# A change to a kernel

A Trainium2 kernel in Tile for eight cores. Each change is traced through the code before it is run; then its result is given, and at the end why.

## The inputs

From the reference program:

~~~python
kernel_name = 'mk_seq_postln_d1_jaxref_r2_a62a91'
~~~

The reference program's inputs, by name, type and shape, before any split over the cores:

~~~text
L0_attn_x: bfloat16 [4, 2048, 512]
L0_attn_fwd_log_real: bfloat16 [128]
L0_attn_fwd_imag: bfloat16 [128]
L0_attn_fwd_B_real: bfloat16 [128, 512]
L0_attn_fwd_B_imag: bfloat16 [128, 512]
L0_attn_fwd_C_real: bfloat16 [512, 128]
L0_attn_fwd_C_imag: bfloat16 [512, 128]
L0_attn_fwd_D: bfloat16 [512]
L0_attn_fwd_log_Delta: bfloat16 [128]
L0_attn_bwd_log_real: bfloat16 [128]
L0_attn_bwd_imag: bfloat16 [128]
L0_attn_bwd_B_real: bfloat16 [128, 512]
L0_attn_bwd_B_imag: bfloat16 [128, 512]
L0_attn_bwd_C_real: bfloat16 [512, 128]
L0_attn_bwd_C_imag: bfloat16 [512, 128]
L0_attn_bwd_D: bfloat16 [512]
L0_attn_bwd_log_Delta: bfloat16 [128]
L0_ffn_weight: bfloat16 [512, 512]
~~~

## The kernel

This version passes the check below.

~~~python
import math
from concourse import bass, mybir
from concourse.libnrt import PhysicalAddress, get_dma_mask_from_physical, logical_to_physical_core_id
BF = mybir.dt.bfloat16
F32 = mybir.dt.float32
I32 = mybir.dt.int32
ACTF = mybir.ActivationFunctionType
ALU = mybir.AluOpType
ENG = mybir.EngineType
H = 512
P = 128
ROWS = 1024
M = ROWS // 2
NCH = 8
CP = M // NCH
TWO_PI = 6.2831850
PI = 3.1415925
RND = 12582912.0
def input_shard_spec():
    return {"L0_attn_x": (("core_a", "core_b"), "hbm", None)}
def _popcount(mask):
    return bin(mask).count("1")
def kernel(tc, ins, outs):
    nc = tc.nc
    out = outs[0][:, :, :]
    x = ins["L0_attn_x"][:, :, :]
    V, S, G, T = nc.vector, nc.scalar, nc.gpsimd, nc.tensor
    dirs = ("fwd", "bwd")
    with (
        tc.sbuf_pool(name="const", bufs=1) as cp,
        tc.sbuf_pool(name="work", bufs=3) as wp,
        tc.psum_pool(name="psg", bufs=3) as pg,
        tc.psum_pool(name="psy", bufs=4) as py,
        tc.psum_pool(name="pss", bufs=1) as pss,
    ):
        def const(shape, dt, name):
            return cp.tile(shape, dt, name=name)
        def small(name, n=2):
            return const([P, n], F32, name)
        halfV = V.partition_id() & 1
        halfT = T.partition_id() & 1
        warm = const([P, H], BF, "warm")
        V.memset(warm[:], 0.0)
        dummy = small("dummy", 1)
        S.activation(out=dummy[:], in_=warm[:, 0:1], func=ACTF.Exp)
        prm = const([P, 3, 3], BF, "prm")
        xr = [const([P, H], BF, f"xr{c}") for c in range(NCH)]
        braw = const([P, 2, 2, H], BF, "braw")
        craw = const([P, 2, 2, 4, P], BF, "craw")
        draw = const([P, 3, 4], BF, "draw")
        wr = const([P, 4, H], BF, "wr")
        col = lambda ap: ap.rearrange("(p o) -> p o", o=1)
        par_names = ("log_Delta", "log_real", "imag")
        for i, eng in ((0, S), (1, nc.sync), (2, S)):
            for d in range(2):
                eng.dma_start(out=prm[:, i, d:d + 1], in_=col(ins[f"L0_attn_{dirs[d]}_{par_names[i]}"][:]))
        halfS = nc.sync.partition_id() & 1
        for c in range(NCH):
            src = halfS * (NCH - 1 - 2 * c) + c
            nc.sync.dma_start(out=xr[c][:], in_=x[0, bass.ds(src * P, P), :])
        for d in range(2):
            for i, part in enumerate(("real", "imag")):
                nc.sync.dma_start(out=braw[:, d, i, :], in_=ins[f"L0_attn_{dirs[d]}_B_{part}"][:, :])
        nc.sync.dma_start(out=wr[:], in_=ins["L0_ffn_weight"][:, :].rearrange("(c p) i -> p c i", p=P))
        for d in range(2):
            for i, part in enumerate(("real", "imag")):
                nc.sync.dma_start(
                    out=craw[:, d, i, :, :],
                    in_=ins[f"L0_attn_{dirs[d]}_C_{part}"][:, :].rearrange("(c p) s -> p c s", p=P),
                )
        for d in range(2):
            with nc.allow_non_contiguous_dma(reason="512 values, one per partition and column"):
                nc.sync.dma_start(out=draw[:, d, :], in_=ins[f"L0_attn_{dirs[d]}_D"][:].rearrange("(c p) -> p c", p=P))
        ident = const([P, 2, P], BF, "ident")
        G.memset(ident[:], 1.0)
        G.affine_select(out=ident[:, 0, :], in_=ident[:, 0, :], pattern=[[-1, P]], compare_op=ALU.is_equal,
                        fill=0.0, base=0, channel_multiplier=1)
        G.affine_select(out=ident[:, 1, :], in_=ident[:, 1, :], pattern=[[1, P]], compare_op=ALU.is_equal,
                        fill=0.0, base=-(P - 1), channel_multiplier=1)
        eye = ident[:, 0, :]
        neye = const([P, P], BF, "neye")
        G.tensor_scalar(out=neye[:], in0=eye, scalar1=-1.0, scalar2=None, op0=ALU.mult)
        tI = const([P, 2, M + 1], F32, "tI")
        G.iota(tI[:, 0, :], pattern=[[2, M + 1]], base=0, channel_multiplier=0, allow_small_or_imprecise_dtypes=True)
        G.iota(tI[:, 1, :], pattern=[[-2, M + 1]], base=2 * M, channel_multiplier=0, allow_small_or_imprecise_dtypes=True)
        ones_f = const([P, P], F32, "ones_f")
        V.memset(ones_f[:], 1.0)
        ones_b = const([P, 1], BF, "ones_b")
        V.memset(ones_b[:], 1.0 / H)
        pi_c = const([P, 1], F32, "pi_c")
        V.memset(pi_c[:], PI / 2)
        mhalf = const([P, 1], F32, "mhalf")
        V.memset(mhalf[:], -0.5)
        jneg = const([P, P], BF, "jneg")
        V.memset(jneg[:], -1.0 / H)
        ms_cm = tc.manual_schedule(engines={ENG.PE, ENG.Activation, ENG.DVE, ENG.Pool, ENG.SP})
        ms_cm.__enter__()
        halfG = G.partition_id() & 1
        wps = pss.tile([P, H], F32, tag="s", name="wps")
        for _ in range(10):
            T.matmul(wps[:], lhsT=warm[:, 0:P], rhs=warm[:], start=True, stop=True)
        flip = const([P, P], BF, "flip")
        V.tensor_copy(out=flip[:], in_=ident[:, bass.ds(halfV, 1), :].rearrange("p o c -> p (o c)"))
        sel = const([P, 3, 2], F32, "sel")
        for i in range(3):
            V.tensor_copy(out=prm[:, i, 2:3], in_=prm[:, i, 0:1])
            V.tensor_copy(out=sel[:, i, :], in_=prm[:, i, bass.ds(halfV, 2)])
        im = sel[:, 2, :]
        da = const([P, 2, 2], F32, "da")
        dl, a = da[:, 0, :], da[:, 1, :]
        S.activation(out=dl, in_=sel[:, 0, :], func=ACTF.Exp)
        S.activation(out=a, in_=sel[:, 1, :], func=ACTF.Exp)
        f, f0, f1 = small("f"), small("f0"), small("f1")
        adl, r, r2 = small("adl"), small("r"), small("r2")
        phs, tr = small("phs", 2), small("tr", 4)
        mag, q1, q2, tiny = small("mag"), small("q1"), small("q2"), small("tiny")
        sre, sim, den, rden, q3 = small("sre"), small("sim"), small("den"), small("rden"), small("q3")
        V.tensor_tensor(out=adl[:], in0=a, in1=dl, op=ALU.mult)
        V.scalar_tensor_tensor(out=f[:], in0=im, scalar=1.0 / (2 * math.pi), in1=dl, op0=ALU.mult, op1=ALU.mult)
        V.tensor_tensor(out=mag[:], in0=a, in1=a, op=ALU.mult)
        S.activation(out=r[:], in_=adl[:], func=ACTF.Exp, scale=-1.0)
        V.tensor_scalar(out=f1[:], in0=f[:], scalar1=RND, scalar2=RND, op0=ALU.add, op1=ALU.subtract)
        V.tensor_tensor(out=q1[:], in0=im, in1=im, op=ALU.mult)
        V.tensor_tensor(out=f0[:], in0=f[:], in1=f1[:], op=ALU.subtract)
        S.activation(out=tr[:, 0:2], in_=f0[:], func=ACTF.Sin, scale=TWO_PI)
        ph = const([P, 2, 2, M + 1], F32, "ph")
        tab = const([P, 2, 3, M + 1], BF, "tab")
        def phases(d):
            G.tensor_scalar(out=ph[:, d, 0, :], in0=tI[:, d, :], scalar1=f0[:, d:d + 1], scalar2=0.0, op0=ALU.mult, op1=ALU.add)
            G.tensor_scalar(out=ph[:, d, 1, :], in0=ph[:, d, 0, :], scalar1=1.0, scalar2=RND, op0=ALU.mult, op1=ALU.add)
            G.tensor_scalar(out=ph[:, d, 1, :], in0=ph[:, d, 1, :], scalar1=-RND, scalar2=1.0, op0=ALU.add, op1=ALU.mult)
            G.tensor_tensor(out=ph[:, d, 0, :], in0=ph[:, d, 0, :], in1=ph[:, d, 1, :], op=ALU.subtract)
        phases(0)
        V.tensor_tensor(out=mag[:], in0=mag[:], in1=q1[:], op=ALU.add)
        V.scalar_tensor_tensor(out=phs[:], in0=f0[:], scalar=-1.0, in1=f0[:], op0=ALU.mult, op1=ALU.max)
        S.activation(out=tr[:, 2:4], in_=phs[:], func=ACTF.Sin, scale=-TWO_PI, bias=pi_c[:])
        V.tensor_scalar(out=tiny[:], in0=mag[:], scalar1=1e-12, scalar2=None, op0=ALU.is_lt)
        V.tensor_tensor(out=r2[:], in0=r[:], in1=r[:], op=ALU.mult)
        V.scalar_tensor_tensor(out=q1[:], in0=a, scalar=1e-6, in1=tiny[:], op0=ALU.add, op1=ALU.mult)
        V.tensor_tensor(out=q2[:], in0=im, in1=tiny[:], op=ALU.mult)
        V.tensor_tensor(out=sre[:], in0=q1[:], in1=a, op=ALU.subtract)
        V.tensor_tensor(out=sim[:], in0=q2[:], in1=im, op=ALU.subtract)
        V.tensor_tensor(out=den[:], in0=sre[:], in1=sre[:], op=ALU.mult)
        V.tensor_tensor(out=q3[:], in0=sim[:], in1=sim[:], op=ALU.mult)
        V.tensor_tensor(out=den[:], in0=den[:], in1=q3[:], op=ALU.add)
        V.reciprocal(out=rden[:], in_=den[:])
        V.tensor_tensor(out=sre[:], in0=sre[:], in1=rden[:], op=ALU.mult)
        V.tensor_tensor(out=sim[:], in0=sim[:], in1=rden[:], op=ALU.mult)
        lre, lim = small("lre"), small("lim")
        cf = const([P, 2, 2], F32, "cf")
        u1, u2, u3, u4 = small("u1"), small("u2"), small("u3"), small("u4")
        V.tensor_tensor(out=lre[:], in0=r[:], in1=tr[:, 2:4], op=ALU.mult)
        V.tensor_tensor(out=lim[:], in0=r[:], in1=tr[:, 0:2], op=ALU.mult)
        V.scalar_tensor_tensor(out=u1[:], in0=lre[:], scalar=-1.0, in1=sre[:], op0=ALU.add, op1=ALU.mult)
        V.scalar_tensor_tensor(out=u3[:], in0=lre[:], scalar=-1.0, in1=sim[:], op0=ALU.add, op1=ALU.mult)
        V.tensor_tensor(out=u2[:], in0=lim[:], in1=sim[:], op=ALU.mult)
        V.tensor_tensor(out=u4[:], in0=lim[:], in1=sre[:], op=ALU.mult)
        V.tensor_tensor(out=cf[:, 0, :], in0=u1[:], in1=u2[:], op=ALU.subtract)
        V.tensor_tensor(out=cf[:, 1, :], in0=u3[:], in1=u4[:], op=ALU.add)
        rb = [const([P, 2, 2, P], BF, f"rb{d}") for d in range(2)]
        def diags(d, e):
            for (i, j, c) in ((0, 0, 0), (0, 1, 1), (1, 0, 1), (1, 1, 0)):
                e.tensor_scalar(out=rb[d][:, i, j, :], in0=neye[:] if (i, j) == (1, 0) else eye, scalar1=cf[:, c, d:d + 1],
                                scalar2=1.0, op0=ALU.mult, op1=ALU.mult)
        diags(0, V)
        xT = const([P, 4, ROWS], BF, "xT")
        xT2 = xT[:].rearrange("p k (m two) -> p k two m", two=2)
        for i in range(4):
            pt = py.tile([P, 4, 2, P], BF, tag="y", name="pt")
            for s_ in range(2):
                for k in range(4):
                    T.transpose(pt[:, k, s_, :], xr[2 * i + s_][:, k * P:(k + 1) * P], flip[:])
            (V.tensor_copy if i > 1 else S.copy)(out=xT[:, :, i * 256:(i + 1) * 256], in_=pt[:].rearrange("p k s c -> p k (s c)"))
        for _ in range(6):
            T.matmul(wps[:], lhsT=warm[:, 0:P], rhs=warm[:], start=True, stop=True)
        WB = [const([P, 4, 2, P], BF, f"WB{d}") for d in range(2)]
        def weights_b(d, e0, e1):
            slot = halfT if d == 0 else 1 - halfT
            for kk, e in ((0, e0), (2, e1)):
                pb = pg.tile([P, 2, 2, P], F32, tag="g", name="pb")
                for k in (kk, kk + 1):
                    for i in range(2):
                        T.matmul(pb[:, k - kk, :, :].rearrange("p a b -> p (a b)"),
                                 lhsT=braw[:, bass.ds(slot, 1), i, k * P:(k + 1) * P].rearrange("p o c -> p (o c)"),
                                 rhs=rb[d][:, i, :, :].rearrange("p a b -> p (a b)"), start=(i == 0), stop=(i == 1))
                (S.copy if e is S else V.tensor_copy)(out=WB[d][:, kk:kk + 2, :, :], in_=pb[:])
        z = const([P, 2, 2, M + 1], BF, "z")
        HM = M // 2
        zin = const([P, 2, 2, M], BF, "zin")
        vv = const([P, 2, 2, M], BF, "vv")
        def project_skipped(d, lo, n):
            ms = slice(lo, lo + n)
            pv = py.tile([P, 2, n], F32, tag="y", name="pv")
            for c in range(2):
                for k in range(4):
                    T.matmul(pv[:, c, :], lhsT=WB[d][:, k, 1 - c, :], rhs=xT2[:, k, d, ms], start=(k == 0), stop=(k == 3))
            S.copy(out=vv[:, d, :, ms], in_=pv[:])
        def project(d, lo, n):
            ms = slice(lo, lo + n)
            pu = py.tile([P, 2, n], F32, tag="y", name="pu")
            for c in range(2):
                for k in range(4):
                    T.matmul(pu[:, c, :], lhsT=WB[d][:, k, c, :], rhs=xT2[:, k, 1 - d, ms], start=(k == 0), stop=False)
                T.matmul(pu[:, c, :], lhsT=dL[d][:, 0, :], rhs=vv[:, d, 1 - c, ms], start=False, stop=False)
                T.matmul(pu[:, c, :], lhsT=dL[d][:, 2 - c, :], rhs=vv[:, d, c, ms], start=False, stop=True)
            uv = wp.tile([P, 2, n], BF, tag="uv", name="uv", bufs=4)
            S.copy(out=uv[:], in_=pu[:])
            return uv
        def rotate(d, lo, n, uv):
            off = lo + (1 if d == 0 else 0)
            ts_ = slice(off, off + n)
            t1 = wp.tile([P, 2, n], BF, tag="t1", name="t1")
            t2 = wp.tile([P, 2, n], BF, tag="t2", name="t2")
            V.tensor_tensor(out=t1[:], in0=tab[:, d, 1:3, ts_], in1=uv[:, 0:1, :].to_broadcast([P, 2, n]), op=ALU.mult)
            V.tensor_tensor(out=t2[:], in0=tab[:, d, 0:2, ts_], in1=uv[:, 1:2, :].to_broadcast([P, 2, n]), op=ALU.mult)
            V.tensor_tensor(out=zin[:, d, :, lo:lo + n], in0=t1[:], in1=t2[:], op=ALU.add)
        def table_cos(d, e):
            if e is S:
                S.activation(out=ph[:, d, 1, :], in_=ph[:, d, 0, :], func=ACTF.Abs)
            else:
                V.scalar_tensor_tensor(out=ph[:, d, 1, :], in0=ph[:, d, 0, :], scalar=-1.0, in1=ph[:, d, 0, :], op0=ALU.mult, op1=ALU.max)
            S.activation(out=tab[:, d, 1, :], in_=ph[:, d, 1, :], func=ACTF.Sin, scale=-TWO_PI, bias=pi_c[:])
        def table_sin(d):
            S.activation(out=tab[:, d, 0, :], in_=ph[:, d, 0, :], func=ACTF.Sin, scale=TWO_PI)
        def table_nsin(d):
            V.tensor_scalar(out=tab[:, d, 2, :], in0=tab[:, d, 0, :], scalar1=-1.0, scalar2=None, op0=ALU.mult)
        CT = [const([P, 2, H], BF, f"CT{d}") for d in range(2)]
        dL = [const([P, 3, P], BF, f"dL{d}") for d in range(2)]
        dD = [const([P, 4, P], BF, f"dD{d}") for d in range(2)]
        drf = const([P, 2, 4], F32, "drf")
        def diag_d(d):
            for k in range(4):
                G.tensor_scalar(out=dD[d][:, k, :], in0=eye, scalar1=drf[:, d, k:k + 1], scalar2=1.0, op0=ALU.mult, op1=ALU.mult)
        def diag_l(d):
            for j_, (c, src) in enumerate(((lre, eye), (lim, eye), (lim, neye[:]))):
                G.tensor_scalar(out=dL[d][:, j_, :], in0=src, scalar1=c[:, d:d + 1], scalar2=1.0, op0=ALU.mult, op1=ALU.mult)
        diag_l(0)
        weights_b(0, V, S)
        table_sin(0)
        table_cos(0, V)
        phases(1)
        table_nsin(0)
        project_skipped(0, 0, HM)
        uvA0 = project(0, 0, HM)
        asum = small("asum", 1)
        wv = wr[:].rearrange("p a b -> p (a b)")
        V.tensor_reduce(out=asum[:], in_=wv, op=ALU.add, axis=mybir.AxisListType.X, apply_absolute_value=True)
        diags(1, G)
        diag_l(1)
        project_skipped(0, HM, HM)
        pa_ = pss.tile([P, 1], F32, tag="s", name="pa_")
        T.matmul(pa_[:], lhsT=ones_f[:], rhs=asum[:], start=True, stop=True)
        uvA1 = project(0, HM, HM)
        table_sin(1)
        wsum = small("wsum", 1)
        wsc, nwsc, thr, nthr = small("wsc", 1), small("nwsc", 1), small("thr", 1), small("nthr", 1)
        S.copy(out=wsum[:], in_=pa_[:])
        G.tensor_scalar(out=wsc[:], in0=wsum[:], scalar1=1.0 / (H * H), scalar2=1e-5, op0=ALU.mult, op1=ALU.max)
        G.tensor_scalar(out=thr[:], in0=wsc[:], scalar1=0.5, scalar2=1.0, op0=ALU.mult, op1=ALU.mult)
        G.tensor_scalar(out=nthr[:], in0=wsc[:], scalar1=-0.5, scalar2=1.0, op0=ALU.mult, op1=ALU.mult)
        G.tensor_scalar(out=nwsc[:], in0=wsc[:], scalar1=-1.0, scalar2=1.0, op0=ALU.mult, op1=ALU.mult)
        G.tensor_copy(out=draw[:, 2, :], in_=draw[:, 0, :])
        G.tensor_copy(out=drf[:], in_=draw[:, bass.ds(halfG, 2), :])
        diag_d(0)
        diag_d(1)
        def scan_a(hh):
            for c in range(2):
                V.tensor_tensor_scan(out=z[:, 0, c, 1 + hh * HM:1 + (hh + 1) * HM], data0=r2[:, 0:1].to_broadcast([P, HM]),
                                     data1=zin[:, 0, c, hh * HM:(hh + 1) * HM],
                                     initial=0.0 if hh == 0 else z[:, 0, c, HM:HM + 1], op0=ALU.mult, op1=ALU.add)
        QM = M // 4
        tn = const([P, 4, H], BF, "tn")
        tp = const([P, 4, H], BF, "tp")
        M2 = const([P, 4, H], BF, "M2")
        mrow = const([P, H], BF, "mrow")
        cmean = small("cmean", 4)
        rotate(0, 0, HM, uvA0)
        scan_a(0)
        weights_b(1, S, S)
        def output_weights(d):
            slot = halfT if d == 0 else 1 - halfT
            pc = pg.tile([P, 2, H], BF, tag="g", name="pc")
            for i in range(2):
                for k in range(4):
                    T.transpose(pc[:, i, k * P:(k + 1) * P],
                                craw[:, bass.ds(slot, 1), i, k, :].rearrange("p o c -> p (o c)"), eye)
            S.copy(out=CT[d][:, 0, :], in_=pc[:, 0, :])
            S.activation(out=CT[d][:, 1, :], in_=pc[:, 1, :], func=ACTF.Copy, scale=-1.0)
        table_cos(1, S)
        project_skipped(1, 3 * QM, QM)
        uvB = project(1, 3 * QM, QM)
        S.activation(out=dummy[:], in_=warm[:, 0:1], func=ACTF.Gelu)
        output_weights(0)
        output_weights(1)
        rotate(0, HM, HM, uvA1)
        scan_a(1)
        cs = const([P, 2], BF, "cs")
        cr = const([P, 2], BF, "cr")
        e1, e2 = small("e1"), small("e2")
        V.tensor_tensor(out=e1[:], in0=tab[:, 0, 0:2, M], in1=z[:, 0, 0, M:M + 1].to_broadcast([P, 2]), op=ALU.mult)
        V.tensor_tensor(out=e2[:], in0=tab[:, 0, 1:3, M], in1=z[:, 0, 1, M:M + 1].to_broadcast([P, 2]), op=ALU.mult)
        V.tensor_tensor(out=cs[:], in0=e1[:], in1=e2[:], op=ALU.add)
        recv = [const([P, 7, H], BF, f"recv{c}") for c in range(NCH)]
        mine = [const([P, H], BF, f"mine{c}") for c in range(NCH)]
        cc_cm = tc.collective(replica_groups=[list(range(8))], shared_outs=[cr[:]] + [t[:] for t in recv], sems=NCH + 1)
        cc = cc_cm.__enter__()
        def place(arm):
            rank = arm.logical % 8
            base = arm.logical - rank
            return rank, base
        for arm in tc.SwitchCoreId([ENG.Pool], n=128):
            rank, base = place(arm)
            peer = logical_to_physical_core_id(base + (rank ^ 1), arm.node_id_4, trn_type="TRN2")
            mask = get_dma_mask_from_physical(int(arm) % 128, peer)
            pa = PhysicalAddress.from_phys(peer, node_id=arm.node_id_4)
            cc.remote_dma(cr[:], cs[:], remote_sem=cc.sems[NCH], pid=pa.pnc, routing_id=pa.rid, dma_engine_mask=mask)
            cc.wait_inc(cc.sems[NCH], _popcount(mask), acquire=[cr[:]])
        table_nsin(1)
        V.tensor_scalar(out=tp[:], in0=wr[:], scalar1=thr[:], scalar2=wsc[:], op0=ALU.is_gt, op1=ALU.mult)
        V.tensor_scalar(out=tn[:], in0=wr[:], scalar1=nthr[:], scalar2=nwsc[:], op0=ALU.is_lt, op1=ALU.mult)
        rotate(1, 3 * QM, QM, uvB)
        pn = pss.tile([P, 4], F32, tag="s", name="pn")
        for i in range(4):
            for n, t_ in enumerate((tp, tn)):
                for o in range(4):
                    T.matmul(pn[:, i:i + 1], lhsT=t_[:, o, i * P:(i + 1) * P], rhs=ones_b[:], start=(n == 0 and o == 0), stop=(n == 1 and o == 3))
        V.tensor_scalar(out=cmean[:], in0=pn[:], scalar1=-1.0, scalar2=-1.0 / H, op0=ALU.mult, op1=ALU.add)
        def ffn_block(i):
            pm = pg.tile([P, 4, P], F32, tag="g", name="pm")
            for o in range(4):
                for n, t_ in enumerate((tp, tn)):
                    T.matmul(pm[:, o, :], lhsT=t_[:, o, i * P:(i + 1) * P], rhs=eye, start=(n == 0), stop=(n == 1 and o != i))
                if o == i:
                    T.matmul(pm[:, o, :], lhsT=eye, rhs=eye, start=False, stop=True)
            src = pm[:].rearrange("p a b -> p (a b)")
            if i % 2:
                V.tensor_scalar(out=M2[:, i, :], in0=src, scalar1=cmean[:, i:i + 1], scalar2=None, op0=ALU.add)
            else:
                S.activation(out=M2[:, i, :], in_=src, func=ACTF.Identity, bias=cmean[:, i:i + 1])
        def center_rows():
            pr = pg.tile([P, H], F32, tag="g", name="pr")
            for i in range(4):
                T.matmul(pr[:], lhsT=jneg[:], rhs=M2[:, i, :], start=(i == 0), stop=(i == 3))
            S.copy(out=mrow[:], in_=pr[:])
        def center_apply(i):
            V.tensor_tensor(out=M2[:, i, :], in0=M2[:, i, :], in1=mrow[:], op=ALU.add)
        G.memset(z[:, 0, :, 0:1], 0.0)
        V.tensor_copy(out=z[:, 1, ::-1, M], in_=cr[:])
        XO = CP + 2
        W1 = CP + 1
        xc, g0, s1, st2, pq, ps, sm, px = {}, {}, {}, {}, {}, {}, {}, {}
        def states(i):
            lo, hi = i * CP, (i + 1) * CP
            xc[i] = wp.tile([P, 2, 2, 2 * CP + 6], BF, tag="xc", name="xc", bufs=4)
            t3 = wp.tile([P, 2, 2, W1], BF, tag="t3", name="t3")
            t4 = wp.tile([P, 2, 2, W1], BF, tag="t4", name="t4")
            js = slice(lo, hi + 1)
            def scan(c):
                init = cr[:, 1 - c:2 - c] if i == NCH - 1 else z[:, 1, c, hi:hi + 1]
                V.tensor_tensor_scan(out=z[:, 1, c, lo:hi][:, ::-1], data0=r2[:, 1:2].to_broadcast([P, CP]),
                                     data1=zin[:, 1, c, lo:hi][:, ::-1], initial=init, op0=ALU.mult, op1=ALU.add)
            return [
                lambda: scan(0),
                lambda: scan(1),
                lambda: V.tensor_tensor(out=t3[:], in0=tab[:, :, 0:2, js], in1=z[:, :, 0:1, js].to_broadcast([P, 2, 2, W1]), op=ALU.mult),
                lambda: V.tensor_tensor(out=t4[:], in0=tab[:, :, 1:3, js], in1=z[:, :, 1:2, js].to_broadcast([P, 2, 2, W1]), op=ALU.mult),
                lambda: V.tensor_tensor(out=xc[i][:, :, :, XO:XO + W1], in0=t3[:], in1=t4[:], op=ALU.add),
            ]
        def half_steps(i):
            ms = slice(i * CP, (i + 1) * CP)
            px[i] = pg.tile([P, 2, 2, CP], F32, tag="g", name="px")
            for d in range(2):
                prev = XO + (0 if d == 0 else 1)
                for c in range(2):
                    o = px[i][:, d, c, :]
                    T.matmul(o, lhsT=dL[d][:, 0, :], rhs=xc[i][:, d, c, prev:prev + CP], start=True, stop=False)
                    T.matmul(o, lhsT=dL[d][:, 1 + c, :], rhs=xc[i][:, d, 1 - c, prev:prev + CP], start=False, stop=True)
        def half_steps_out(i):
            V.tensor_tensor(out=xc[i][:, :, :, 0:CP], in0=px[i][:], in1=vv[:, :, :, i * CP:(i + 1) * CP], op=ALU.add)
        yps = {}
        def outputs(i, d, hcs=range(4)):
            ms = slice(i * CP, (i + 1) * CP)
            own = XO + (1 if d == 0 else 0)
            if hcs[0] == 0:
                yps[d] = py.tile([P, 4, P], F32, tag="y", name="yp")
            yv = yps[d][:].rearrange("p k (m two) -> p k two m", two=2)
            for hc in hcs:
                hs = slice(hc * P, (hc + 1) * P)
                T.matmul(yv[:, hc, :, :], lhsT=dD[d][:, hc, :], rhs=xT2[:, hc, :, ms], start=True, stop=False)
                for j in range(2):
                    mv_ = xc[i][:, d, 1 - j, 0:2 * own].rearrange("p (two c) -> p two c", two=2)[:, :, 0:CP]
                    if d == 1:
                        mv_ = mv_[:, ::-1, :]
                    T.matmul(yv[:, hc, :, :], lhsT=CT[d][:, j, hs], rhs=mv_, start=False, stop=(j == 1))
            if hcs[-1] == 3:
                gt = wp.tile([P, 4, P], BF, tag=f"g{d}", name="gt")
                S.activation(out=gt[:], in_=yps[d][:], func=ACTF.Gelu)
                g0[i, d] = gt
        def sum_a(i):
            s1[i] = wp.tile([P, 4, P], BF, tag="s1", name="s1")
            G.tensor_tensor(out=s1[i][:], in0=g0[i, 0][:], in1=xT[:, :, i * P:(i + 1) * P], op=ALU.add)
        def sum_b(i):
            st2[i] = wp.tile([P, 2, 4, P], BF, tag="st2", name="st2")
            V.tensor_tensor(out=st2[i][:, 0, :, :], in0=s1[i][:], in1=g0[i, 1][:], op=ALU.add)
            V.tensor_tensor(out=st2[i][:, 1, :, ::-1], in0=s1[i][:], in1=g0[i, 1][:], op=ALU.add)
        def squares(i):
            sq = wp.tile([P, 4, P], BF, tag="sq", name="sq")
            v = st2[i][:, bass.ds(halfG, 1), :, :].rearrange("p o k c -> p (o k) c")
            G.tensor_tensor(out=sq[:], in0=v, in1=v, op=ALU.mult)
            return sq
        stk = lambda i, k: st2[i][:, bass.ds(halfT, 1), k, :].rearrange("p o c -> p (o c)")
        def ffn(i):
            pq[i] = pg.tile([P, H], F32, tag="g", name="pq")
            for k in range(4):
                T.matmul(pq[i][:], lhsT=stk(i, k), rhs=M2[:, k, :], start=(k == 0), stop=(k == 3))
            sm[i] = wp.tile([P, 8], F32, tag="sm", name="sm")
            qs = wp.tile([P, H], BF, tag="qs", name="qs")
            S.activation(out=qs[:], in_=pq[i][:], func=ACTF.Square, accum_out=sm[i][:, 6:7])
        def sums(i, sq):
            ps[i] = pss.tile([P, 2], F32, tag="s", name="ps")
            for k in range(4):
                T.matmul(ps[i][:, 0:1], lhsT=stk(i, k), rhs=ones_b[:], start=(k == 0), stop=(k == 3))
            for k in range(4):
                T.matmul(ps[i][:, 1:2], lhsT=sq[:, k, :], rhs=ones_b[:], start=(k == 0), stop=(k == 3))
        def norm(i):
            c_ = lambda j: sm[i][:, j:j + 1]
            return [
                lambda: V.tensor_copy(out=sm[i][:, 0:2], in_=ps[i][:]),
                lambda: V.tensor_scalar(out=c_(7), in0=c_(6), scalar1=1.0 / H, scalar2=1e-10, op0=ALU.mult, op1=ALU.add),
                lambda: V.scalar_tensor_tensor(out=c_(2), in0=c_(0), scalar=-1.0, in1=c_(0), op0=ALU.mult, op1=ALU.mult),
                lambda: V.tensor_scalar(out=c_(3), in0=c_(1), scalar1=c_(2), scalar2=1e-5, op0=ALU.add, op1=ALU.mult),
                lambda: V.tensor_tensor(out=c_(3), in0=c_(3), in1=c_(7), op=ALU.add),
                lambda: G.tensor_tensor(out=c_(4), in0=c_(3), in1=mhalf[:], op=ALU.pow),
            ]
        def run(*lists):
            for k in range(max(len(l) for l in lists)):
                for l in lists:
                    if k < len(l):
                        l[k]()
        def finish(i):
            S.activation(out=mine[i][:], in_=pq[i][:], func=ACTF.Copy, scale=sm[i][:, 4:5])
        ov = out.flatten().rearrange("(r c p f) -> c p r f", r=8, c=NCH, p=P)
        def gather(c):
            for arm in tc.SwitchCoreId([ENG.Pool, ENG.SP], n=128):
                rank, base = place(arm)
                phys = lambda r_: logical_to_physical_core_id(base + r_, arm.node_id_4, trn_type="TRN2")
                root = phys(0)
                if rank == 0:
                    tot = sum(_popcount(get_dma_mask_from_physical(phys(r_), root)) for r_ in range(1, 8))
                    cc.wait_inc(cc.sems[c], tot, acquire=[recv[c][:]])
                    nc.sync.dma_start(out=ov[c][:, 0, :], in_=mine[c][:])
                    nc.sync.dma_start(out=ov[c][:, 2::2, :], in_=recv[c][:, 1::2, :])
                    nc.sync.dma_start(out=ov[NCH - 1 - c][:, 1::2, :], in_=recv[c][:, 0::2, :])
                else:
                    mask = get_dma_mask_from_physical(int(arm) % 128, root)
                    pa = PhysicalAddress.from_phys(root, node_id=arm.node_id_4)
                    cc.remote_dma(recv[c][:, rank - 1, :], mine[c][:], remote_sem=cc.sems[c],
                                  pid=pa.pnc, routing_id=pa.rid, dma_engine_mask=mask)
        order = list(reversed(range(NCH)))
        run(states(order[0]))
        ffn_block(0)
        ffn_block(1)
        half_steps(order[0])
        half_steps_out(order[0])
        outputs(order[0], 0)
        sum_a(order[0])
        ffn_block(2)
        outputs(order[0], 1)
        ffn_block(3)
        run(states(order[1]))
        half_steps(order[1])
        half_steps_out(order[1])
        center_rows()
        sum_b(order[0])
        for i in range(4):
            center_apply(i)
        sq = {}
        uvq = {}
        project_skipped(1, 2 * QM, QM)
        uvq[2] = project(1, 2 * QM, QM)
        rotate(1, 2 * QM, QM, uvq[2])
        run(states(order[2]))
        for n in range(1, NCH + 1):
            i = order[n] if n < NCH else None
            prv = order[n - 1]
            if i is not None:
                outputs(i, 0)
            if n > 1:
                sum_b(prv)
            if n + 1 < NCH:
                half_steps(order[n + 1])
                half_steps_out(order[n + 1])
            sq[prv] = squares(prv)
            if i is not None:
                outputs(i, 1, [0, 1])
                sum_a(i)
            ffn(prv)
            if i is not None:
                outputs(i, 1, [2, 3])
            work = []
            if n in (2, 4):
                q = 2 - n // 2
                rotate(1, q * QM, QM, uvq[q])
            if n > 1:
                work.append(norm(order[n - 2]))
            if n + 2 < NCH:
                work.append(states(order[n + 2]))
            if work:
                run(*work)
            if n > 1:
                finish(order[n - 2])
            sums(prv, sq[prv])
            if n in (1, 3):
                q = 1 - n // 2
                project_skipped(1, q * QM, QM)
                uvq[q] = project(1, q * QM, QM)
            if n > 1:
                gather(order[n - 2])
        last = order[-1]
        run(norm(last))
        finish(last)
        gather(last)
        cc_cm.__exit__(None, None, None)
        ms_cm.__exit__(None, None, None)
~~~

## The check

Each version is built for the chip and then run in the instruction-level simulator with its race detector on. The run must end, and the outputs must be finite and agree with the reference within bounds. A version can fail by a data race, a semaphore race, a deadlock, NaN or inf, wrong values, a read of memory that it has not written, or a refusal by the build. The simulator fills memory that was never written with NaN and refuses most reads of bytes that still belong to an earlier tile. Tile gives a tile its slot at its first write; tiles of one tag take their slots in the order in which the code first writes them, while other ready work may be reordered; a deadlock over slots is found when the kernel is built. The race detector takes semaphore waits and drains, with what follows from them, as order. Queue order serves between TensorE's matmuls and transposes, except in the row-tile case below; on another engine it does not order a compute instruction's write after an earlier compute instruction's read, whatever the distance. It also counts as data races, when nothing orders them, two engines on one PSUM bank and 32-partition quadrant, reads included; two matmuls from different row tiles of one tiling mode into one bank and quadrant; and two Pool instructions in which different Q7 cores both read or both write the same 16 partitions, the cores being counted from each operand's start partition. A wait on an engine's compute instruction covers its earlier compute instructions. Most reads of SBUF or PSUM bytes last written under another tensor's name are refused, padding included.

## Change 1, to the kernel above

~~~diff
--- before.py
+++ after.py
@@ -37,8 +37,9 @@
             return cp.tile(shape, dt, name=name)
         def small(name, n=2):
             return const([P, n], F32, name)
-        halfV = V.partition_id() & 1
-        halfT = T.partition_id() & 1
+        ms_cm = tc.manual_schedule(engines={ENG.PE, ENG.Activation, ENG.DVE, ENG.Pool, ENG.SP})
+        ms_cm.__enter__()
+        halfS = nc.sync.partition_id() & 1
         warm = const([P, H], BF, "warm")
         V.memset(warm[:], 0.0)
         dummy = small("dummy", 1)
@@ -50,17 +51,20 @@
         draw = const([P, 3, 4], BF, "draw")
         wr = const([P, 4, H], BF, "wr")
         col = lambda ap: ap.rearrange("(p o) -> p o", o=1)
-        par_names = ("log_Delta", "log_real", "imag")
-        for i, eng in ((0, S), (1, nc.sync), (2, S)):
+        for i, name in enumerate(("log_Delta", "log_real", "imag")):
             for d in range(2):
-                eng.dma_start(out=prm[:, i, d:d + 1], in_=col(ins[f"L0_attn_{dirs[d]}_{par_names[i]}"][:]))
-        halfS = nc.sync.partition_id() & 1
-        for c in range(NCH):
+                S.dma_start(out=prm[:, i, d:d + 1], in_=col(ins[f"L0_attn_{dirs[d]}_{name}"][:]))
+        halfA = S.partition_id() & 1
+        def load_x(c):
             src = halfS * (NCH - 1 - 2 * c) + c
             nc.sync.dma_start(out=xr[c][:], in_=x[0, bass.ds(src * P, P), :])
+        for c in range(4):
+            load_x(c)
         for d in range(2):
             for i, part in enumerate(("real", "imag")):
                 nc.sync.dma_start(out=braw[:, d, i, :], in_=ins[f"L0_attn_{dirs[d]}_B_{part}"][:, :])
+        for c in range(4, NCH):
+            load_x(c)
         nc.sync.dma_start(out=wr[:], in_=ins["L0_ffn_weight"][:, :].rearrange("(c p) i -> p c i", p=P))
         for d in range(2):
             for i, part in enumerate(("real", "imag")):
@@ -93,11 +97,11 @@
         V.memset(mhalf[:], -0.5)
         jneg = const([P, P], BF, "jneg")
         V.memset(jneg[:], -1.0 / H)
-        ms_cm = tc.manual_schedule(engines={ENG.PE, ENG.Activation, ENG.DVE, ENG.Pool, ENG.SP})
-        ms_cm.__enter__()
+        halfV = V.partition_id() & 1
+        halfT = T.partition_id() & 1
         halfG = G.partition_id() & 1
         wps = pss.tile([P, H], F32, tag="s", name="wps")
-        for _ in range(10):
+        for _ in range(7):
             T.matmul(wps[:], lhsT=warm[:, 0:P], rhs=warm[:], start=True, stop=True)
         flip = const([P, P], BF, "flip")
         V.tensor_copy(out=flip[:], in_=ident[:, bass.ds(halfV, 1), :].rearrange("p o c -> p (o c)"))
@@ -165,14 +169,12 @@
         diags(0, V)
         xT = const([P, 4, ROWS], BF, "xT")
         xT2 = xT[:].rearrange("p k (m two) -> p k two m", two=2)
-        for i in range(4):
+        def transpose_x(i, e):
             pt = py.tile([P, 4, 2, P], BF, tag="y", name="pt")
             for s_ in range(2):
                 for k in range(4):
                     T.transpose(pt[:, k, s_, :], xr[2 * i + s_][:, k * P:(k + 1) * P], flip[:])
-            (V.tensor_copy if i > 1 else S.copy)(out=xT[:, :, i * 256:(i + 1) * 256], in_=pt[:].rearrange("p k s c -> p k (s c)"))
-        for _ in range(6):
-            T.matmul(wps[:], lhsT=warm[:, 0:P], rhs=warm[:], start=True, stop=True)
+            e(out=xT[:, :, i * 256:(i + 1) * 256], in_=pt[:].rearrange("p k s c -> p k (s c)"))
         WB = [const([P, 4, 2, P], BF, f"WB{d}") for d in range(2)]
         def weights_b(d, e0, e1):
             slot = halfT if d == 0 else 1 - halfT
@@ -203,7 +205,7 @@
                     T.matmul(pu[:, c, :], lhsT=WB[d][:, k, c, :], rhs=xT2[:, k, 1 - d, ms], start=(k == 0), stop=False)
                 T.matmul(pu[:, c, :], lhsT=dL[d][:, 0, :], rhs=vv[:, d, 1 - c, ms], start=False, stop=False)
                 T.matmul(pu[:, c, :], lhsT=dL[d][:, 2 - c, :], rhs=vv[:, d, c, ms], start=False, stop=True)
-            uv = wp.tile([P, 2, n], BF, tag="uv", name="uv", bufs=4)
+            uv = const([P, 2, n], BF, f"uv{d}_{lo}")
             S.copy(out=uv[:], in_=pu[:])
             return uv
         def rotate(d, lo, n, uv):
@@ -214,11 +216,13 @@
             V.tensor_tensor(out=t1[:], in0=tab[:, d, 1:3, ts_], in1=uv[:, 0:1, :].to_broadcast([P, 2, n]), op=ALU.mult)
             V.tensor_tensor(out=t2[:], in0=tab[:, d, 0:2, ts_], in1=uv[:, 1:2, :].to_broadcast([P, 2, n]), op=ALU.mult)
             V.tensor_tensor(out=zin[:, d, :, lo:lo + n], in0=t1[:], in1=t2[:], op=ALU.add)
-        def table_cos(d, e):
-            if e is S:
-                S.activation(out=ph[:, d, 1, :], in_=ph[:, d, 0, :], func=ACTF.Abs)
+        def table_abs(d, e):
+            if e is G:
+                G.tensor_scalar(out=ph[:, d, 1, :], in0=ph[:, d, 0, :], scalar1=-1.0, scalar2=1.0, op0=ALU.mult, op1=ALU.mult)
+                G.tensor_tensor(out=ph[:, d, 1, :], in0=ph[:, d, 0, :], in1=ph[:, d, 1, :], op=ALU.max)
             else:
                 V.scalar_tensor_tensor(out=ph[:, d, 1, :], in0=ph[:, d, 0, :], scalar=-1.0, in1=ph[:, d, 0, :], op0=ALU.mult, op1=ALU.max)
+        def table_cos(d):
             S.activation(out=tab[:, d, 1, :], in_=ph[:, d, 1, :], func=ACTF.Sin, scale=-TWO_PI, bias=pi_c[:])
         def table_sin(d):
             S.activation(out=tab[:, d, 0, :], in_=ph[:, d, 0, :], func=ACTF.Sin, scale=TWO_PI)
@@ -235,34 +239,38 @@
             for j_, (c, src) in enumerate(((lre, eye), (lim, eye), (lim, neye[:]))):
                 G.tensor_scalar(out=dL[d][:, j_, :], in0=src, scalar1=c[:, d:d + 1], scalar2=1.0, op0=ALU.mult, op1=ALU.mult)
         diag_l(0)
+        transpose_x(0, S.copy)
+        transpose_x(1, S.copy)
         weights_b(0, V, S)
         table_sin(0)
-        table_cos(0, V)
         phases(1)
+        transpose_x(2, V.tensor_copy)
+        transpose_x(3, V.tensor_copy)
+        table_abs(0, V)
+        project_skipped(0, 0, HM)
+        table_cos(0)
         table_nsin(0)
-        project_skipped(0, 0, HM)
-        uvA0 = project(0, 0, HM)
+        project_skipped(0, HM, HM)
         asum = small("asum", 1)
         wv = wr[:].rearrange("p a b -> p (a b)")
         V.tensor_reduce(out=asum[:], in_=wv, op=ALU.add, axis=mybir.AxisListType.X, apply_absolute_value=True)
-        diags(1, G)
-        diag_l(1)
-        project_skipped(0, HM, HM)
+        uvA0 = project(0, 0, HM)
         pa_ = pss.tile([P, 1], F32, tag="s", name="pa_")
         T.matmul(pa_[:], lhsT=ones_f[:], rhs=asum[:], start=True, stop=True)
-        uvA1 = project(0, HM, HM)
-        table_sin(1)
+        diags(1, G)
         wsum = small("wsum", 1)
         wsc, nwsc, thr, nthr = small("wsc", 1), small("nwsc", 1), small("thr", 1), small("nthr", 1)
         S.copy(out=wsum[:], in_=pa_[:])
+        table_sin(1)
+        uvA1 = project(0, HM, HM)
         G.tensor_scalar(out=wsc[:], in0=wsum[:], scalar1=1.0 / (H * H), scalar2=1e-5, op0=ALU.mult, op1=ALU.max)
         G.tensor_scalar(out=thr[:], in0=wsc[:], scalar1=0.5, scalar2=1.0, op0=ALU.mult, op1=ALU.mult)
         G.tensor_scalar(out=nthr[:], in0=wsc[:], scalar1=-0.5, scalar2=1.0, op0=ALU.mult, op1=ALU.mult)
         G.tensor_scalar(out=nwsc[:], in0=wsc[:], scalar1=-1.0, scalar2=1.0, op0=ALU.mult, op1=ALU.mult)
+        diag_l(1)
+        table_abs(1, G)
         G.tensor_copy(out=draw[:, 2, :], in_=draw[:, 0, :])
         G.tensor_copy(out=drf[:], in_=draw[:, bass.ds(halfG, 2), :])
-        diag_d(0)
-        diag_d(1)
         def scan_a(hh):
             for c in range(2):
                 V.tensor_tensor_scan(out=z[:, 0, c, 1 + hh * HM:1 + (hh + 1) * HM], data0=r2[:, 0:1].to_broadcast([P, HM]),
@@ -274,9 +282,6 @@
         M2 = const([P, 4, H], BF, "M2")
         mrow = const([P, H], BF, "mrow")
         cmean = small("cmean", 4)
-        rotate(0, 0, HM, uvA0)
-        scan_a(0)
-        weights_b(1, S, S)
         def output_weights(d):
             slot = halfT if d == 0 else 1 - halfT
             pc = pg.tile([P, 2, H], BF, tag="g", name="pc")
@@ -284,14 +289,23 @@
                 for k in range(4):
                     T.transpose(pc[:, i, k * P:(k + 1) * P],
                                 craw[:, bass.ds(slot, 1), i, k, :].rearrange("p o c -> p (o c)"), eye)
+            return pc
+        def output_weights_out(d, pc):
             S.copy(out=CT[d][:, 0, :], in_=pc[:, 0, :])
             S.activation(out=CT[d][:, 1, :], in_=pc[:, 1, :], func=ACTF.Copy, scale=-1.0)
-        table_cos(1, S)
-        project_skipped(1, 3 * QM, QM)
-        uvB = project(1, 3 * QM, QM)
+        rotate(0, 0, HM, uvA0)
+        scan_a(0)
+        weights_b(1, S, S)
+        pc0 = output_weights(0)
+        table_cos(1)
+        project_skipped(1, HM, HM)
+        pc1 = output_weights(1)
+        uvq = {}
+        uvq[3] = project(1, 3 * QM, QM)
         S.activation(out=dummy[:], in_=warm[:, 0:1], func=ACTF.Gelu)
-        output_weights(0)
-        output_weights(1)
+        output_weights_out(0, pc0)
+        uvq[2] = project(1, 2 * QM, QM)
+        output_weights_out(1, pc1)
         rotate(0, HM, HM, uvA1)
         scan_a(1)
         cs = const([P, 2], BF, "cs")
@@ -318,13 +332,14 @@
         table_nsin(1)
         V.tensor_scalar(out=tp[:], in0=wr[:], scalar1=thr[:], scalar2=wsc[:], op0=ALU.is_gt, op1=ALU.mult)
         V.tensor_scalar(out=tn[:], in0=wr[:], scalar1=nthr[:], scalar2=nwsc[:], op0=ALU.is_lt, op1=ALU.mult)
-        rotate(1, 3 * QM, QM, uvB)
+        diag_d(0)
+        diag_d(1)
+        rotate(1, 3 * QM, QM, uvq[3])
         pn = pss.tile([P, 4], F32, tag="s", name="pn")
         for i in range(4):
             for n, t_ in enumerate((tp, tn)):
                 for o in range(4):
                     T.matmul(pn[:, i:i + 1], lhsT=t_[:, o, i * P:(i + 1) * P], rhs=ones_b[:], start=(n == 0 and o == 0), stop=(n == 1 and o == 3))
-        V.tensor_scalar(out=cmean[:], in0=pn[:], scalar1=-1.0, scalar2=-1.0 / H, op0=ALU.mult, op1=ALU.add)
         def ffn_block(i):
             pm = pg.tile([P, 4, P], F32, tag="g", name="pm")
             for o in range(4):
@@ -333,7 +348,7 @@
                 if o == i:
                     T.matmul(pm[:, o, :], lhsT=eye, rhs=eye, start=False, stop=True)
             src = pm[:].rearrange("p a b -> p (a b)")
-            if i % 2:
+            if i < 2:
                 V.tensor_scalar(out=M2[:, i, :], in0=src, scalar1=cmean[:, i:i + 1], scalar2=None, op0=ALU.add)
             else:
                 S.activation(out=M2[:, i, :], in_=src, func=ACTF.Identity, bias=cmean[:, i:i + 1])
@@ -405,8 +420,8 @@
             V.tensor_tensor(out=st2[i][:, 1, :, ::-1], in0=s1[i][:], in1=g0[i, 1][:], op=ALU.add)
         def squares(i):
             sq = wp.tile([P, 4, P], BF, tag="sq", name="sq")
-            v = st2[i][:, bass.ds(halfG, 1), :, :].rearrange("p o k c -> p (o k) c")
-            G.tensor_tensor(out=sq[:], in0=v, in1=v, op=ALU.mult)
+            v = st2[i][:, bass.ds(halfA, 1), :, :].rearrange("p o k c -> p (o k) c")
+            S.activation(out=sq[:], in_=v, func=ACTF.Square)
             return sq
         stk = lambda i, k: st2[i][:, bass.ds(halfT, 1), k, :].rearrange("p o c -> p (o c)")
         def ffn(i):
@@ -458,64 +473,67 @@
                                   pid=pa.pnc, routing_id=pa.rid, dma_engine_mask=mask)
         order = list(reversed(range(NCH)))
         run(states(order[0]))
+        V.tensor_scalar(out=cmean[:], in0=pn[:], scalar1=-1.0, scalar2=-1.0 / H, op0=ALU.mult, op1=ALU.add)
         ffn_block(0)
-        ffn_block(1)
         half_steps(order[0])
         half_steps_out(order[0])
+        ffn_block(1)
+        ffn_block(2)
         outputs(order[0], 0)
+        ffn_block(3)
         sum_a(order[0])
-        ffn_block(2)
         outputs(order[0], 1)
-        ffn_block(3)
         run(states(order[1]))
+        center_rows()
         half_steps(order[1])
         half_steps_out(order[1])
-        center_rows()
         sum_b(order[0])
         for i in range(4):
             center_apply(i)
+        rotate(1, 2 * QM, QM, uvq[2])
         sq = {}
-        uvq = {}
-        project_skipped(1, 2 * QM, QM)
-        uvq[2] = project(1, 2 * QM, QM)
-        rotate(1, 2 * QM, QM, uvq[2])
-        run(states(order[2]))
         for n in range(1, NCH + 1):
             i = order[n] if n < NCH else None
             prv = order[n - 1]
             if i is not None:
                 outputs(i, 0)
+            if n == 1:
+                sq[prv] = squares(prv)
+                ffn(prv)
+                sums(prv, sq[prv])
+            if n == 2:
+                rotate(1, QM, QM, uvq[1])
+            if n == 4:
+                rotate(1, 0, QM, uvq[0])
+            work = []
             if n > 1:
-                sum_b(prv)
+                work.append(norm(order[n - 2]))
+            if n + 1 < NCH:
+                work.append(states(order[n + 1]))
+            if work:
+                run(*work)
+            if i is not None:
+                sum_a(i)
             if n + 1 < NCH:
                 half_steps(order[n + 1])
                 half_steps_out(order[n + 1])
-            sq[prv] = squares(prv)
-            if i is not None:
-                outputs(i, 1, [0, 1])
-                sum_a(i)
-            ffn(prv)
-            if i is not None:
-                outputs(i, 1, [2, 3])
-            work = []
-            if n in (2, 4):
-                q = 2 - n // 2
-                rotate(1, q * QM, QM, uvq[q])
-            if n > 1:
-                work.append(norm(order[n - 2]))
-            if n + 2 < NCH:
-                work.append(states(order[n + 2]))
-            if work:
-                run(*work)
             if n > 1:
                 finish(order[n - 2])
-            sums(prv, sq[prv])
-            if n in (1, 3):
-                q = 1 - n // 2
-                project_skipped(1, q * QM, QM)
-                uvq[q] = project(1, q * QM, QM)
+            if i is not None:
+                outputs(i, 1)
+            if n > 1:
+                sq[prv] = squares(prv)
+                ffn(prv)
+                sums(prv, sq[prv])
+            if i is not None:
+                sum_b(i)
             if n > 1:
                 gather(order[n - 2])
+            if n == 1:
+                project_skipped(1, 0, HM)
+                uvq[1] = project(1, QM, QM)
+            if n == 2:
+                uvq[0] = project(1, 0, QM)
         last = order[-1]
         run(norm(last))
         finish(last)
~~~

### Trace

Step 1. The diff, in order.
- `manual_schedule` opens first; `halfS` is read there; `halfV`, `halfT` move below `jneg`.
- All `prm` loads go on `S`; `halfA` is new; `xr` loads are split around `braw`.
- Seven warm-up matmuls into `wps` instead of ten; the later six go.
- `transpose_x(i, e)` replaces the loop (tag "y").
- `uv` becomes a `const` tile per (d, lo).
- `table_cos` is split into `table_abs` (V or G) and the Sin.
- Projections, `diags(1, G)`, `diag_l(1)` and `diag_d` move.
- `output_weights` returns `pc`; the evacuation is separate (tag "g").
- `cmean` moves after `states(order[0])`; `ffn_block` uses V for i<2.
- `squares` runs on `S` with `halfA`.
- The main loop is reordered: "g", "y" and "s" slots, `vv`, `zin`, `st2`.

Step 2. Names and early order. `halfV` is first used by `flip`, `halfT` by `weights_b` and `halfG` by `drf`, all later than their definitions. `halfA` is defined beside the `prm` loads and used in the main loop. `warm` is memset by V before the dummy Exp on `S`. The `S` queue then issues six DMAs, which wait on no data. `uvq` is created before `uvq[3]`, and the second `uvq = {}` is removed, so no entry is lost.

Step 3. Do the `uv` names collide? The calls are (0,0), (0,256), (1,384), (1,256), (1,128), (1,0): six different names. Bytes per partition: 2×1024 + 4×512 = 4096, against four slots of 2×256×2 = 1024, also 4096. Space does not grow.

Step 4. Start-up on tag "y" (4 banks). PE writes pt0, pt1, the pb pair, pt2, pt3, then pv(0,0), pv(0,256), pu(0,0), pu(0,256). `S` empties pt0 and pt1, then the second pb. V runs `diags(0, V)`, the first pb copy, pt2, pt3, `table_abs(0, V)`. Could `S` block at `table_cos(0)`? It needs `table_abs(0, V)`, after the pt3 copy; pt3 has its own fourth slot, and PE reaches it after `weights_b(0)`, whose matmuls need only `rb[0]`, `xr`-independent `braw`. pv(0,0) reuses pt0, which `S.copy` empties earlier. No cycle.

Step 5. Tag "s", one bank. `wps` has only PE writes. `pa_` is read by `S.copy(out=wsum[:], in_=pa_[:])`, which on `S` follows the uvA0 copy; PE made pu(0,0) just before `pa_`. `pn` then follows. Its reader `cmean` now comes after `states(7)`. Before it, V needs only `cr`, `zin` and tables, none made by PE after `pn`. `cmean` precedes `ffn_block(0)` in code, so `M2` reads a written bias. `sums(7)` comes at n=1, long after.

Step 6. The Pool chain. Order: `phases(1)`, `diags(1, G)`, `wsc` to `nwsc`, `diag_l(1)`, `table_abs(1, G)`, `drf`, the `cr` exchange, `diag_d`. `wsc` waits for `wsum`, thus for V's `asum`; V does nothing that needs `diag_l(1)` before that. `table_sin(1)` on `S` needs only `phases(1)`. `weights_b(1)` needs `rb[1]`, ready early. `table_cos(1)` on `S` waits for `table_abs(1, G)`, whose inputs are already past. The exchange waits for the peer's `cs`, which needs uvA1 and `scan_a(1)` and nothing from later Pool work. `dD` is first read in `outputs(7, 0)`, after the exchange on both sides.

`table_abs` on G writes `-ph`, then takes max with all operands in SBUF and 128 partitions. Core k reads its own 16 partitions, so no cross-core overlap arises, and the in-place form has equal extents.

Step 7. Tag "g", 3 banks, as if slots went strictly in turn: pb 0,1,2,0; pc0 1; pc1 2; pm0 0; px7 1; pm1 2; pm2 0; pm3 1; pr 2; px6 0; pq7 1; px5 2; px4 0; pq6 1; px3 2; pq5 0; px2 1.
- pc1 needs the third pb emptied: the `S` copies of `weights_b(1, S, S)` come first.
- px7 needs pc0 emptied by `output_weights_out(0, pc0)`. On `S` that lies behind the uvq[3] copy, whose PE work precedes px7.
- pm3 needs `half_steps_out(7)`, on V after `M2[0]`; its input px7 is already on PE.
- pq6 at n=2 needs at most `finish(7)`, which `S` runs before `outputs(6...)`-style work of that trip's second half, after V's `norm(7)`. That norm needs `sums(7)`, done at n=1.
- px2 at n=4 needs at most pq6 finished: `finish(order[1])` sits in trip 3.
- At n=7 no px is made; at n=8 `finish(order[6])` runs, then the tail handles `last`.

Correction to the pq6 line: at n=2, i is 5, and `S` runs gelu(5,0), `finish(7)`, gelu(5,1), then the squares and `ffn(6)`; `finish(7)` still precedes.

Step 8. Is any `zin` or `vv` range read before its write? `states` 7 and 6 use `zin` 384..512 from `rotate(1, 3*QM...)`. Trips 1 and 2 (chunks 5, 4) use 256..384, rotated before the loop. Trip 3 (chunk 3) needs 192..256, rotated at n=2 from `uvq[1]`, projected at the end of n=1. Trip 5 (chunk 1) needs 64..128, rotated at n=4 from `uvq[0]`, projected at n=2. For `vv`, `project_skipped(1, HM, HM)` covers 256..512 for chunks 7 to 4; chunk 3's `half_steps_out` is in trip 3, after `project_skipped(1, 0, HM)` in trip 1. The pv tile is 2×256×4 = 2048 bytes, one bank.

Step 9. Loop data. `outputs(order[n])` uses `xc` completed in trip n-1, or pre-loop for chunk 6. `sum_b(order[n])` ends trip n, and `squares`, `ffn` and `sums` use it in trip n+1; for chunk 7 it precedes the loop. Tag "st2" has 3 slots and two live. `xc` with 4 slots reuses order[n-3], last read in trip n-3. `ps` is emptied by `norm(order[n-2])` before `sums(order[n-1])` writes it. Every chunk gets one norm, finish and gather.

Step 10. `squares` on `S`: input is [P,4,P] after `p o k c -> p (o k) c`, sliced with `S`'s own register; Square is already used on that engine. `sq` stays bf16, so values keep their rounding class.

Step 11. Can the gather stall? The root's Pool waits for seven senders in `gather`; senders wait only for their own `mine`, and the pairwise exchange is already over. PSUM sharing stays one live tile per bank, with Tile's waits between engines.

Step 12. Forecast: nothing traced breaks. The riskiest new access is the later `pn` read and the slot chain pq7→pq6. It closes with `finish(order[n - 2])`, issued before `ffn(prv)` in each trip and fed by `norm` ahead of `sums`. A residual risk is an unseen builder rule for the longer manual schedule or for Pool's max.

Verdict before the run: it passes the check (chance of passing: 86 in 100).

### Result

The version was refused by the build.

~~~text
AssertionError: tensor_tensor on nc.gpsimd: max with in0 dt.float32, in1 dt.float32 and out dt.float32 has no Pool-engine datapath: with a floating-point out the Pool engine runs only pow, or add, subtract and mult on floating-point inputs (neuron-cc: NCC_IBIR766 "the Pool engine only supports pow/add/subtract/mult for float TensorTensor", or NCC_IXCG966 / NCC_IXCG083 when in0 is a 32- or 64-bit integer); use nc.vector.tensor_tensor
~~~

## Trying a fix

The message refuses a `tensor_tensor` on `nc.gpsimd`: `max` with in0, in1 and out all `dt.float32` has no Pool datapath; Pool runs only pow, add, subtract and mult on such inputs. `ph` is an F32 tile, and the change's call `table_abs(1, G)` reaches the new line `G.tensor_tensor(out=ph[:, d, 1, :], in0=ph[:, d, 0, :], in1=ph[:, d, 1, :], op=ALU.max)`. The former code took `ACTF.Abs` on `S` for d = 1. A repair has to supply the absolute value on Pool from permitted forms. `wsc` already runs mult followed by max in a Pool `tensor_scalar` with immediate scalars, so max(2x, 0) comes from that form, and subtracting x gives x for positive x and -x for negative x, exactly. This keeps the work on Pool, where the change put it, instead of returning it to `S` or `V`. No other printed Pool `tensor_tensor` uses max.

~~~diff
--- before.py
+++ after.py
@@ -219,6 +219,6 @@
         def table_abs(d, e):
             if e is G:
-                G.tensor_scalar(out=ph[:, d, 1, :], in0=ph[:, d, 0, :], scalar1=-1.0, scalar2=1.0, op0=ALU.mult, op1=ALU.mult)
-                G.tensor_tensor(out=ph[:, d, 1, :], in0=ph[:, d, 0, :], in1=ph[:, d, 1, :], op=ALU.max)
+                G.tensor_scalar(out=ph[:, d, 1, :], in0=ph[:, d, 0, :], scalar1=2.0, scalar2=0.0, op0=ALU.mult, op1=ALU.max)
+                G.tensor_tensor(out=ph[:, d, 1, :], in0=ph[:, d, 1, :], in1=ph[:, d, 0, :], op=ALU.subtract)
             else:
                 V.scalar_tensor_tensor(out=ph[:, d, 1, :], in0=ph[:, d, 0, :], scalar=-1.0, in1=ph[:, d, 0, :], op0=ALU.mult, op1=ALU.max)
~~~

Both patched instructions use operation forms that already stand in the kernel on Pool: mult then max in `wsc`, float subtract in `phases`. Doubling and subtracting are exact here, so the cosine table keeps its values. Instruction count, tiles and space stay the same, and each Q7 core stays on its own partitions. The build stopped early, so a deadlock over slots or a race in the reordered loop may still be hidden; the recounted slot orders show none. Chance of passing: 84 in 100.

The patched version passed the check.

The run confirms that the form mult then max, followed by a subtract, builds on Pool and keeps the outputs within bounds; the patched version was not run on a chip. The patch cures the fault and adds no order: the absolute value stays on Pool, where the change put it, and nothing of the change is given up. The reordered loop also passed the race detector. The absolute value did not have to stay on Pool, as the try says of a repair: the message itself names `nc.vector.tensor_tensor`. No other printed line needs the same repair.

## Why change 1 failed

Whether Pool can run an instruction depends on the instruction, the ALU operation and the operand dtypes together. The rule comes from the build's message, and the tries apply it rightly. Before the change, the absolute value for d = 1 ran as `ACTF.Abs` on `S` and for d = 0 on `V`. Pool's `G.tensor_tensor` calls used subtract, add, mult and pow, so none of them broke the rule.

On a chip. The build refuses this version, so no program exists and nothing reaches a chip.

The trace in hindsight. Step 6 went wrong by omission. It says that `table_abs` on G "writes `-ph`, then takes max with all operands in SBUF and 128 partitions", and closes on memory placement and core overlap. Whether Pool has a two-tensor float max was never asked; step 12 then named "Pool's max" only as a residual risk. The printed code gave a warning: `ALU.max` was the only operation among Pool's `tensor_tensor` calls that the kernel had not already run there. The one Pool max, in the line for `wsc`, belongs to `tensor_scalar`. It could not support the new call, but it did offer the form that the patched version uses.

Step 11 says that the root's Pool waits for seven senders in `gather`, which is false. `cc.wait_inc` here only announces the count and holds no engine; what waits is the later `nc.sync.dma_start` calls that read `recv[c]`, the buffer in `acquire=`. This does not decide the result. The orders of first writes in steps 4, 5 and 7 hold, and the patched version built with them unchanged.

To carry over. When a change moves elementwise work to Pool, check the pair of instruction and ALU operation with the operand dtypes: with a floating-point output, `tensor_tensor` there takes only pow, or add, subtract and mult on floating-point inputs, and a max allowed in `tensor_scalar` does not vouch for it.
